# A change to a kernel

A Trainium2 kernel in Tile for eight cores. Each change is traced through the code before it is run; then its result is given, and at the end why.

## The inputs

From the reference program:

~~~python
kernel_name = 'mk_flamingo_gated_d1_seqx_r4_f5d297'
~~~

The reference program's inputs, by name, type and shape, before any split over the cores:

~~~text
x: bfloat16 [4, 512, 512]
ctx_512: bfloat16 [4, 512, 128]
g_xattn: bfloat16 [1]
g_ffn: bfloat16 [1]
L0_xattn_W: bfloat16 [1, 256]
L0_xattn_b: bfloat16 [1]
L0_ffn_w1: bfloat16 [1408, 512]
L0_ffn_w2: bfloat16 [1408, 512]
L0_ffn_w3: bfloat16 [512, 1408]
~~~

## The kernel

This version passes the check below.

~~~python
from concourse import bass, mybir
from concourse.replica_groups import get_cc_xor_peer_info
ACT = mybir.ActivationFunctionType
OP = mybir.AluOpType
AX = mybir.AxisListType
BF = mybir.dt.bfloat16
F32 = mybir.dt.float32
F16 = mybir.dt.float16
I16 = mybir.dt.int16
P = 128
D = 512
H = 1408
NJ = 11
NW = 1408 * 512
MAGIC = 1536.0
def input_shard_spec():
    return {
        "x": (("core_a", "core_b"), "hbm", None),
        "ctx_512": (("core_a", "core_b"), None, None),
        "L0_ffn_w1": (("core_a", "core_b", "hbm"), None),
        "L0_ffn_w2": (("core_a", "core_b", "hbm"), None),
        "L0_ffn_w3": (("core_a", "core_b", "hbm"), None),
    }
def kernel(tc, ins, outs):
    nc = tc.nc
    V, S, G, T, SP = nc.vector, nc.scalar, nc.gpsimd, nc.tensor, nc.sync
    out = outs[0]
    out_rows = out.rearrange("b s d -> (b s) d")
    groups = [list(range(8))]
    cgroups = [(0, 4), (4, 8), (8, 11)]
    from contextlib import ExitStack
    with ExitStack() as es:
        sb = es.enter_context(tc.sbuf_pool(name="sb", bufs=1))
        ps = es.enter_context(tc.psum_pool(name="ps", bufs=1))
        def st(shape, dt, name):
            return sb.tile(shape, dt, name=name)
        def dep(frm, to):
            tc.add_manual_dep(
                frm.ins, to.ins.name,
                mybir.DependencyInfo(mybir.DependencyClass.Sync, mybir.DependencyReason.DATA), reason="order",
            )
        xb = st([P, 2, D], BF, "xb")
        xv = ins["x"][0].rearrange("(t p) d -> p t d", p=P)
        ctxn = st([P, 4, P], BF, "ctxn")
        wn = [st([88, 2, D], BF, f"wn{i}") for i in range(2)]
        w3n = st([64, H], BF, "w3n")
        gsb = st([P, 3], BF, "gsb")
        wcol = st([P, 2], BF, "wcol")
        def bc1(nm):
            return ins[nm].rearrange("(a o) -> a o", a=1).partition_broadcast(P)
        for i in range(2):
            SP.dma_start(out=wn[i][:], in_=ins[f"L0_ffn_w{i + 1}"].rearrange("(a p) d -> p a d", p=88))
        SP.dma_start(out=w3n[:], in_=ins["L0_ffn_w3"][:, :])
        SP.dma_start(out=ctxn[:], in_=ins["ctx_512"][0].rearrange("(q p) c -> p q c", p=P))
        SP.dma_start(out=wcol[:], in_=ins["L0_xattn_W"][0].rearrange("(c p) -> p c", p=P))
        SP.dma_start(out=xb[:, 0, :], in_=xv[:, 0, :])
        SP.dma_start(out=gsb[:, 1:2], in_=bc1("g_xattn"))
        SP.dma_start(out=gsb[:, 0:1], in_=bc1("L0_xattn_b"))
        SP.dma_start(out=xb[:, 1, :], in_=xv[:, 1, :])
        G.dma_start(out=gsb[:, 2:3], in_=bc1("g_ffn"))
        E_ = mybir.EngineType
        es.enter_context(tc.manual_schedule(engines={E_.PE, E_.DVE, E_.Activation, E_.Pool}))
        onesb = st([P, 512], BF, "onesb")
        V.memset(onesb[:], 1.0)
        idb = st([P, P], BF, "idb")
        G.affine_select(idb[:], onesb[:, 0:P], pattern=[[1, P]], compare_op=OP.is_equal, fill=0.0, base=0, channel_multiplier=-1)
        warm = st([P, 2], F32, "warm")
        S.activation(warm[:, 0:1], onesb[:, 0:1], ACT.Silu)
        ones = st([P, P], F32, "ones")
        V.memset(ones[:], 1.0)
        nhalf = st([P, 1], F32, "nhalf")
        V.memset(nhalf[:], -0.5)
        nmag = st([P, 1], F32, "nmag")
        V.memset(nmag[:], -MAGIC)
        idh = st([P, P], F16, "idh")
        wsum = st([P, 4], F32, "wsum")
        V.memset(wsum[:], 0.0)
        part = st([1, 4], F32, "part")
        V.memset(part[:], 0.0)
        onesn = st([1, P], F32, "onesn")
        V.memset(onesn[:], 1.0 / NW)
        sm = ps.tile([P, 512], F32, name="sm", tag="sm")
        def warmup(n):
            for i in range(n):
                T.matmul(sm[:, 64:512], onesb[:, 0:P], onesb[:, 0:448], start=True, stop=True)
        every = st([1, 8, 4], F32, "every")
        w1all = [st([P, 8, 4, 88], BF, f"w1all{a}") for a in range(2)]
        w2all = [st([P, 8, 4, 88], BF, f"w2all{a}") for a in range(2)]
        w3all = st([P, 8, NJ, 64], BF, "w3all")
        recv = [st([P, 7, n], BF, f"recv{i}") for i, n in enumerate((512, 256, 256))]
        cc = es.enter_context(
            tc.collective(
                replica_groups=groups,
                shared_outs=[every[:], w1all[0][:], w1all[1][:], w2all[0][:], w2all[1][:], w3all[:]] + [r[:] for r in recv],
                sems=9,
            )
        )
        pidG = G.partition_id()
        hm = st([P, 2], F32, "hm")
        G.memset(hm[:], 0.0)
        G.memset(hm[:, bass.ds(pidG % 2, 1)], 1.0)
        c = st([P, 2, D], F32, "c")
        xq = st([P, 2, D], F16, "xq")
        xT = st([P, 2, 4, P], BF, "xT")
        stt = st([P, 2, 6], F32, "stt")
        mv = st([P, 2, 2], F32, "mv")
        rr = st([P, 2], F32, "rr")
        xc = st([P, 2, D], F32, "xc")
        sc_ = st([P, 2, D], F32, "sc_")
        mx = st([P, 2], F32, "mx")
        isx = st([P, 2], F32, "isx")
        ss = st([P, 2], F32, "ss")
        nk = st([P, 2], F32, "nk")
        nk2 = st([P, 2], F32, "nk2")
        junk = st([P, D], F32, "junk")
        s12 = st([P, 2, 2], F32, "s12")
        fl2 = st([P, 2], F32, "fl2")
        kk = st([P, 2], F32, "kk")
        wm = st([P, 4], F32, "wm")
        ws = st([P, 4], F32, "ws")
        tg = st([P, 2], F32, "tg")
        k3 = st([P, 1], F32, "k3")
        k4 = st([P, 1], F32, "k4")
        k3d = st([P, 1], F32, "k3d")
        th = st([P, 2, D], F32, "th")
        thm = st([P, 2], F32, "thm")
        c1k = st([P, 2, D], F32, "c1k")
        wr = [st([P, 2, 352], BF, f"wr{i}") for i in range(2)]
        w3r = st([P, NJ * 64], BF, "w3r")
        wq = [st([P, 2, 352], BF, f"wq{i}") for i in range(2)]
        w3q = st([P, NJ * 64], BF, "w3q")
        wi = es.enter_context(tc.sbuf_pool(name="wi", bufs=4))
        def c1_(t):
            return slice(t, t + 1)
        def bn(t):
            V.bn_stats(stt[:, t, :], xb[:, t, :])
        def aggr(t):
            c1 = c1_(t)
            V.bn_aggr(mv[:, t, :], stt[:, t, :])
        def aggr2(t):
            c1 = c1_(t)
            V.tensor_scalar(rr[:, c1], mv[:, t, 1:2], 1e-5, None, op0=OP.add)
            G.tensor_tensor(rr[:, c1], rr[:, c1], nhalf[:], op=OP.pow)
        def rr2(t):
            c1 = c1_(t)
            V.tensor_scalar(rr[:, c1], rr[:, c1], k4[:], 1.0, op0=OP.mult, op1=OP.add)
        def rr3(t):
            c1 = c1_(t)
            V.tensor_scalar(nk2[:, c1], mv[:, t, 0:1], -1.0, rr[:, c1], op0=OP.mult, op1=OP.mult)
        def tanh(t):
            S.activation(th[:, t, :], psj[:], ACT.Tanh, bias=sib[:, t : t + 1], scale=0.5, accum_out=thm[:, t : t + 1])
        def shift(t):
            c1 = c1_(t)
            V.scalar_tensor_tensor(nk[:, c1], thm[:, c1], k3d[:], nk2[:, c1], op0=OP.mult, op1=OP.add)
        def xcenter(t):
            S.activation(xc[:, t, :], xb[:, t, :], ACT.Identity, scale=rr[:, t : t + 1], bias=nk[:, t : t + 1])
        def cadd(t):
            V.scalar_tensor_tensor(c[:, t, :], th[:, t, :], k3[:], xc[:, t, :], op0=OP.mult, op1=OP.add)
        def csq(t):
            S.activation(junk[:], c[:, t, :], ACT.Square, accum_out=ss[:, c1_(t)])
        def cmax(t):
            V.tensor_reduce(mx[:, c1_(t)], c[:, t, :], axis=AX.X, op=OP.max, apply_absolute_value=True)
        def xinv(t):
            c1 = c1_(t)
            V.tensor_scalar(mx[:, c1], mx[:, c1], 3.1622777e-11, 1.0 / 127.0, op0=OP.max, op1=OP.mult)
        def xinv2(t):
            c1 = c1_(t)
            V.reciprocal(isx[:, c1], mx[:, c1])
        def xquant(t):
            V.tensor_scalar(xq[:, t, :], c[:, t, :], isx[:, c1_(t)], MAGIC, op0=OP.mult, op1=OP.add)
            tp = ps.tile([P, 1024], F16, name="b", tag="b", bufs=7)
            for k in range(4):
                T.transpose(tp[:, k * P : (k + 1) * P], xq[:, t, k * P : (k + 1) * P], idh[:])
            return tp
        def xevac(t, tp, eng):
            dst = xT[:, t].rearrange("p k m -> p (k m)")
            if eng is V:
                V.tensor_scalar(dst, tp[:, 0:512], MAGIC, None, op0=OP.subtract)
            else:
                S.activation(dst, tp[:, 0:512], ACT.Identity, bias=nmag[:])
        def xrms(t):
            c1 = c1_(t)
            V.tensor_scalar(ss[:, c1], ss[:, c1], (1.0 + 1e-6) / D, 1e-11, op0=OP.mult, op1=OP.add)
            G.tensor_tensor(ss[:, c1], ss[:, c1], nhalf[:], op=OP.pow)
        def xscales(t):
            c1 = c1_(t)
            V.tensor_scalar(s12[:, t, :], wm[:, 0:2], ss[:, c1], mx[:, c1], op0=OP.mult, op1=OP.mult)
        def xtail(t):
            c1 = c1_(t)
            V.reciprocal(fl2[:, c1], s12[:, t, 1:2])
            V.tensor_scalar(fl2[:, c1], fl2[:, c1], 1e-8, None, op0=OP.mult)
            V.scalar_tensor_tensor(kk[:, c1], thm[:, c1], k3d[:], mv[:, t, 0:1], op0=OP.mult, op1=OP.subtract)
            V.tensor_scalar(kk[:, c1], kk[:, c1], -1.0, k3[:], op0=OP.mult, op1=OP.add)
            V.tensor_tensor(s22[:, c1], s12[:, t, 1:2], s12[:, t, 1:2], op=OP.mult)
            G.tensor_scalar(c1k[:, t, :], c[:, t, :], kk[:, c1], 1.0, op0=OP.add, op1=OP.mult)
        def wquant(src, dst, sc, n):
            q = wi.tile([P, 1024], I16, name="q", tag="q")
            V.tensor_scalar(q[:, 0:n], src, sc, None, op0=OP.mult)
            V.tensor_scalar(dst, q[:, 0:n], 1.0, -1.0, op0=OP.min, op1=OP.max)
        gate = st([P, 2, H], F32, "gate")
        av = st([P, 2, H], F32, "av")
        amx = st([P, 2, 4], F32, "amx")
        asq = st([P, 2, 4], F32, "asq")
        junk2 = st([P, 8, 88], F32, "junk2")
        def uview(tile_, t, a, q):
            return tile_[:, t, :].rearrange("p (r a i) -> p a r i", a=2, i=88)[:, a, 4 * q : 4 * q + 4, :]
        def half_mm(t, wall, q):
            pu = ps.tile([P, 512], F32, name="b", tag="b", bufs=7)
            pv = pu[:, 0:352].rearrange("p (r i) -> p r i", r=4)
            for k in range(4):
                T.matmul(pv, xT[:, t, k, :], wall[:, 4 * q : 4 * q + 4, k, :], start=(k == 0), stop=(k == 3))
            return pv
        def gmm(t, a, q):
            pv = half_mm(t, w1all[a], q)
            S.activation(uview(gate, t, a, q), pv, ACT.Silu, scale=s12[:, t, 0:1])
        def umm(t, a, q):
            pv = half_mm(t, w2all[a], q)
            V.tensor_tensor(uview(av, t, a, q), pv, uview(gate, t, a, q), op=OP.mult)
        def umax(t, a, q):
            g = 2 * a + q
            V.tensor_reduce(amx[:, t, g : g + 1], uview(av, t, a, q), axis=AX.XY, op=OP.max, apply_absolute_value=True)
        def usq(t, a, q):
            g = 2 * a + q
            S.activation(junk2[:, 0:4, :], uview(av, t, a, q), ACT.Square, accum_out=asq[:, t, g : g + 1])
        am = st([P, 2], F32, "am")
        ia = st([P, 2], F32, "ia")
        sa = st([P, 2], F32, "sa")
        yy = st([P, 2], F32, "yy")
        aq = st([P, 2, H], F16, "aq")
        aT = st([P, 2, NJ, P], BF, "aT")
        ob = st([P, 2, D], BF, "ob")
        s22 = st([P, 2], F32, "s22")
        def mpre(t):
            c1 = c1_(t)
            V.tensor_reduce(am[:, c1], amx[:, t, 0:3], axis=AX.X, op=OP.max)
            V.tensor_scalar(am[:, c1], am[:, c1], fl2[:, c1], None, op0=OP.max)
        def mscale(t):
            c1 = c1_(t)
            V.tensor_scalar(am[:, c1], amx[:, t, 3:4], am[:, c1], 1.0 / 127.0, op0=OP.max, op1=OP.mult)
            V.reciprocal(ia[:, c1], am[:, c1])
        def mquant(t, gi, eng):
            a, b = cgroups[gi]
            sl = slice(a * P, b * P)
            eng.tensor_scalar(aq[:, t, sl], av[:, t, sl], ia[:, c1_(t)], MAGIC, op0=OP.mult, op1=OP.add)
        def mtr(t, gi):
            a, b = cgroups[gi]
            tp = ps.tile([P, 1024], F16, name="b", tag="b", bufs=7)
            for j in range(a, b):
                T.transpose(tp[:, (j - a) * P : (j - a + 1) * P], aq[:, t, j * P : (j + 1) * P], idh[:])
            return tp
        def mevac(t, gi, tp, eng):
            a, b = cgroups[gi]
            n = (b - a) * P
            dst = aT[:, t, a:b].rearrange("p j m -> p (j m)")
            if eng is V:
                V.tensor_scalar(dst, tp[:, 0:n], MAGIC, None, op0=OP.subtract)
            else:
                S.activation(dst, tp[:, 0:n], ACT.Identity, bias=nmag[:])
        def mout(t):
            c1 = c1_(t)
            V.tensor_reduce(sa[:, c1], asq[:, t, :], axis=AX.X, op=OP.add)
            V.tensor_scalar(sa[:, c1], sa[:, c1], s22[:, c1], 1.0 / H, op0=OP.mult, op1=OP.mult)
            V.tensor_scalar(sa[:, c1], sa[:, c1], 1e-6, None, op0=OP.add)
            G.tensor_tensor(sa[:, c1], sa[:, c1], nhalf[:], op=OP.pow)
        def myy(t):
            c1 = c1_(t)
            V.tensor_scalar(yy[:, c1], am[:, c1], s12[:, t, 1:2], wm[:, 2:3], op0=OP.mult, op1=OP.mult)
            V.tensor_scalar(yy[:, c1], yy[:, c1], sa[:, c1], tg[:, 1:2], op0=OP.mult, op1=OP.mult)
        s3 = {}
        def stage3mm(t, gi, h=None):
            rs = slice(0, 8) if h is None else slice(4 * h, 4 * h + 4)
            if gi == 0:
                s3[t, h] = ps.tile([P, 512], F32, name="b", tag="b", bufs=7)
            w = 512 if h is None else 256
            a, b = cgroups[gi]
            for j in range(a, b):
                T.matmul(
                    s3[t, h][:, 0:w].rearrange("p (r d) -> p r d", d=64), aT[:, t, j, :], w3all[:, rs, j, :],
                    start=(j == 0), stop=(j == NJ - 1),
                )
        def fin(t, h=None):
            cs = slice(0, 512) if h is None else slice(256 * h, 256 * h + 256)
            V.scalar_tensor_tensor(
                ob[:, t, cs], s3[t, h][:, 0 : cs.stop - cs.start], yy[:, c1_(t)], c1k[:, t, cs], op0=OP.mult, op1=OP.add
            )
        def gather(i, t, c0, c1):
            rv = recv[i]
            for arm in tc.SwitchCoreId([mybir.EngineType.Pool, mybir.EngineType.SP], n=256):
                me = arm.logical % 8
                if me != 0:
                    peer = get_cc_xor_peer_info(arm.logical, me, node_id_4=arm.node_id_4)
                    cc.remote_dma(
                        rv[:, me - 1, :], ob[:, t, c0:c1], remote_sem=cc.sems[6 + i],
                        pid=peer.peer_pid, routing_id=peer.peer_routing_id, dma_engine_mask=peer.peer_dma_mask,
                    )
                else:
                    cc.wait_entry_barrier(synchronizes=[])
                    total = 0
                    for r in range(1, 8):
                        back = get_cc_xor_peer_info(arm.logical + r, r, node_id_4=arm.node_id_4)
                        total += bin(back.peer_dma_mask).count("1")
                    SP.dma_start(out=out_rows[t * P : (t + 1) * P, c0:c1], in_=ob[:, t, c0:c1])
                    cc.wait_inc(cc.sems[6 + i], total, acquire=[rv[:]])
                    dst = out_rows.rearrange("(r h p) d -> p r h d", r=8, h=2)
                    SP.dma_start(out=dst[:, 1:8, t, c0:c1], in_=rv[:])
        def tile_tp(dt=BF):
            return ps.tile([P, 1024], dt, name="b", tag="b", bufs=7)
        def w12_tr(i):
            tp = tile_tp()
            for a in range(2):
                for k in range(4):
                    o = a * 352 + k * 88
                    T.transpose(tp[:, o : o + 88], wn[i][:, a, k * P : (k + 1) * P], idb[0:88, 0:88])
            return tp
        qa = {}
        def wq1(i, a):
            qa[i, a] = q = wi.tile([P, 1024], I16, name="q", tag="q")
            V.tensor_scalar(q[:, 0:352], wr[i][:, a, :], ws[:, i : i + 1], None, op0=OP.mult)
        def wq2(i, a):
            V.tensor_scalar(wq[i][:, a, :], qa[i, a][:, 0:352], 1.0, -1.0, op0=OP.min, op1=OP.max)
        def wsend(i, a):
            dst = (w1all, w2all)[i][a]
            sem = cc.sems[1 + 2 * i + a]
            n = cc.remote_dma_broadcast_einops(
                dst[:].rearrange("p r k i -> p r (k i)"), wq[i][:, a, :], remote_sem=sem, repeat="R p f -> S p R f"
            )
            cc.wait_inc(sem, n, acquire=[dst[:]])
        V.tensor_copy(idh[:], idb[:])
        wjunk = st([P, 1024], BF, "wjunk")
        t1 = w12_tr(0)
        S.activation(wjunk[0:88, :], wn[0][:].rearrange("p a d -> p (a d)"), ACT.Abs, accum_out=wsum[0:88, 0:1])
        V.tensor_reduce(wsum[0:88, 1:2], wn[1][:], axis=AX.XY, op=OP.add, apply_absolute_value=True)
        t2 = w12_tr(1)
        S.activation(wjunk[0:64, 0:896], w3n[:, 0:896], ACT.Abs, accum_out=wsum[0:64, 2:3])
        V.tensor_reduce(wsum[0:64, 3:4], w3n[:, 896:1408], axis=AX.X, op=OP.add, apply_absolute_value=True)
        S.activation(wr[0][:].rearrange("p a f -> p (a f)"), t1[:, 0:704], ACT.Copy)
        wjb = st([P, P], BF, "wjb")
        wcm = st([P, 2], BF, "wcm")
        G.tensor_scalar(wjb[:], onesb[:, 0:P], wcol[:, 1:2], 0.0, op0=OP.mult, op1=OP.add)
        G.tensor_scalar(wcm[:], hm[:], wcol[:, 0:1], 0.0, op0=OP.mult, op1=OP.add)
        ct = tile_tp()
        for q in range(4):
            T.transpose(ct[:, q * P : (q + 1) * P], ctxn[:, q, :], idb[:])
        T.matmul(sm[0:1, 0:4], ones[:, 0:1], wsum[:], start=True, stop=True)
        V.tensor_copy(part[:], sm[0:1, 0:4])
        inc = cc.remote_dma_broadcast_einops(every[:], part[:], remote_sem=cc.sems[0], repeat="R p f -> S p R f")
        cc.wait_inc(cc.sems[0], inc, acquire=[every[:]])
        ctT = st([P, 4 * P], BF, "ctT")
        V.tensor_copy(ctT[:], ct[:, 0 : 4 * P])
        S.activation(tg[:, 0:1], gsb[:, 1:2], ACT.Tanh)
        sib = st([P, 2], F32, "sib")
        for t in range(2):
            for h in range(2):
                T.matmul(
                    sm[:, 8 + t : 9 + t], ctT[:, (2 * h + t) * P : (2 * h + t + 1) * P], wcm[:, h : h + 1],
                    start=(h == 0), stop=(h == 1),
                )
        psj = ps.tile([P, 512], F32, name="b", tag="b", bufs=7)
        T.matmul(psj[:], wjb[:], ctT[:], start=True, stop=True)
        S.activation(wr[1][:].rearrange("p a f -> p (a f)"), t2[:, 0:704], ACT.Copy)
        bn(0)
        V.tensor_scalar(sib[:], sm[:, 8:10], gsb[:, 0:1], 0.5, op0=OP.add, op1=OP.mult)
        aggr(0)
        V.tensor_scalar(k3[:], tg[:, 0:1], 0.3, None, op0=OP.mult)
        V.tensor_scalar(k4[:], tg[:, 0:1], 0.4, None, op0=OP.mult)
        aggr2(0)
        tanh(0)
        V.tensor_scalar(k3d[:], tg[:, 0:1], -0.3 / D, None, op0=OP.mult)
        bn(1)
        T.matmul(sm[:, 16:48], onesn[:], every[:].rearrange("p r f -> p (r f)"), start=True, stop=True)
        V.tensor_reduce(wm[:], sm[:, 16:48].rearrange("p (r f) -> p f r", r=8), axis=AX.X, op=OP.add)
        aggr(1)
        tanh(1)
        V.tensor_tensor(wm[:, 2:3], wm[:, 2:3], wm[:, 3:4], op=OP.add)
        aggr2(1)
        V.tensor_scalar(wm[:], wm[:], 1e-5, None, op0=OP.max)
        rr2(0)
        V.reciprocal(ws[:], wm[:])
        rr3(0)
        wq1(0, 0)
        shift(0)
        wq2(0, 0)
        wsend(0, 0)
        t3 = tile_tp()
        for j in range(NJ):
            T.transpose(t3[:, j * 64 : (j + 1) * 64], w3n[:, j * P : (j + 1) * P], idb[0:64, 0:64])
        xcenter(0)
        rr2(1)
        wq1(1, 0)
        rr3(1)
        wq2(1, 0)
        shift(1)
        wsend(1, 0)
        xcenter(1)
        cadd(0)
        csq(0)
        cmax(0)
        warmup(9)
        xinv(0)
        xrms(0)
        xinv2(0)
        wq1(0, 1)
        tx0 = xquant(0)
        wq2(0, 1)
        warmup(6)
        wsend(0, 1)
        cadd(1)
        xevac(0, tx0, S)
        xscales(0)
        S.activation(w3r[:], t3[:, 0 : NJ * 64], ACT.Copy)
        csq(1)
        cmax(1)
        gmm(0, 0, 0)
        wq1(1, 1)
        xinv(1)
        wq2(1, 1)
        wsend(1, 1)
        xinv2(1)
        xrms(1)
        gmm(0, 0, 1)
        tx1 = xquant(1)
        w3i = wi.tile([P, 1024], I16, name="q", tag="q")
        V.tensor_scalar(w3i[:, 0 : NJ * 64], w3r[:], ws[:, 2:3], None, op0=OP.mult)
        V.tensor_scalar(w3q[:], w3i[:, 0 : NJ * 64], 1.0, -1.0, op0=OP.min, op1=OP.max)
        xevac(1, tx1, V)
        i3 = cc.remote_dma_broadcast_einops(
            w3all[:].rearrange("p r j d -> p r (j d)"), w3q[:], remote_sem=cc.sems[5], repeat="R p f -> S p R f"
        )
        cc.wait_inc(cc.sems[5], i3, acquire=[w3all[:]])
        xscales(1)
        umm(0, 0, 0)
        umax(0, 0, 0)
        umm(0, 0, 1)
        umax(0, 0, 1)
        xtail(0)
        gmm(1, 0, 0)
        usq(0, 0, 0)
        gmm(1, 0, 1)
        usq(0, 0, 1)
        gmm(0, 1, 0)
        xtail(1)
        gmm(0, 1, 1)
        S.activation(tg[:, 1:2], gsb[:, 2:3], ACT.Tanh)
        umm(0, 1, 0)
        usq(0, 1, 0)
        umax(0, 1, 0)
        umm(0, 1, 1)
        mpre(0)
        umax(0, 1, 1)
        usq(0, 1, 1)
        mscale(0)
        mquant(0, 0, V)
        mquant(0, 2, G)
        mquant(0, 1, V)
        umm(1, 0, 0)
        umax(1, 0, 0)
        umm(1, 0, 1)
        umax(1, 0, 1)
        mout(0)
        gmm(1, 1, 0)
        gmm(1, 1, 1)
        usq(1, 0, 0)
        usq(1, 0, 1)
        umm(1, 1, 0)
        umax(1, 1, 0)
        ta = [mtr(0, 0)]
        mevac(0, 0, ta[0], S)
        ta.append(mtr(0, 1))
        mevac(0, 1, ta[1], S)
        ta.append(mtr(0, 2))
        mevac(0, 2, ta[2], S)
        umm(1, 1, 1)
        usq(1, 1, 0)
        mpre(1)
        umax(1, 1, 1)
        usq(1, 1, 1)
        mscale(1)
        for gi in range(3):
            stage3mm(0, gi)
        mquant(1, 0, V)
        mquant(1, 2, G)
        mquant(1, 1, V)
        mout(1)
        myy(0)
        tb = [mtr(1, 0)]
        mevac(1, 0, tb[0], S)
        tb.append(mtr(1, 1))
        mevac(1, 1, tb[1], V)
        tb.append(mtr(1, 2))
        mevac(1, 2, tb[2], S)
        fin(0)
        gather(0, 0, 0, 512)
        myy(1)
        for gi in range(3):
            stage3mm(1, gi, 0)
        for gi in range(3):
            stage3mm(1, gi, 1)
        fin(1, 0)
        gather(1, 1, 0, 256)
        fin(1, 1)
        gather(2, 1, 256, 512)
~~~

## The check

Each version is built for the chip and then run in the instruction-level simulator with its race detector on. The run must end, and the outputs must be finite and agree with the reference within bounds. A version can fail by a data race, a semaphore race, a deadlock, NaN or inf, wrong values, a read of memory that it has not written, or a refusal by the build. The simulator fills memory that was never written with NaN and refuses most reads of bytes that still belong to an earlier tile. Tile gives a tile its slot at its first write; tiles of one tag take their slots in the order in which the code first writes them, while other ready work may be reordered; a deadlock over slots is found when the kernel is built.

## Change 1, to the kernel above

~~~diff
--- before.py
+++ after.py
@@ -72,6 +72,8 @@
         V.memset(nhalf[:], -0.5)
         nmag = st([P, 1], F32, "nmag")
         V.memset(nmag[:], -MAGIC)
+        mag = st([P, 1], F32, "mag")
+        V.memset(mag[:], MAGIC)
         idh = st([P, P], F16, "idh")
         wsum = st([P, 4], F32, "wsum")
         V.memset(wsum[:], 0.0)
@@ -213,9 +215,9 @@
         def gmm(t, a, q):
             pv = half_mm(t, w1all[a], q)
             S.activation(uview(gate, t, a, q), pv, ACT.Silu, scale=s12[:, t, 0:1])
-        def umm(t, a, q):
+        def umm(t, a, q, eng=V):
             pv = half_mm(t, w2all[a], q)
-            V.tensor_tensor(uview(av, t, a, q), pv, uview(gate, t, a, q), op=OP.mult)
+            eng.tensor_tensor(uview(av, t, a, q), pv, uview(gate, t, a, q), op=OP.mult)
         def umax(t, a, q):
             g = 2 * a + q
             V.tensor_reduce(amx[:, t, g : g + 1], uview(av, t, a, q), axis=AX.XY, op=OP.max, apply_absolute_value=True)
@@ -237,11 +239,17 @@
         def mscale(t):
             c1 = c1_(t)
             V.tensor_scalar(am[:, c1], amx[:, t, 3:4], am[:, c1], 1.0 / 127.0, op0=OP.max, op1=OP.mult)
-            V.reciprocal(ia[:, c1], am[:, c1])
+            if t == 0:
+                V.reciprocal(ia[:, c1], am[:, c1])
         def mquant(t, gi, eng):
             a, b = cgroups[gi]
             sl = slice(a * P, b * P)
-            eng.tensor_scalar(aq[:, t, sl], av[:, t, sl], ia[:, c1_(t)], MAGIC, op0=OP.mult, op1=OP.add)
+            if eng is S:
+                S.activation(aq[:, t, sl], av[:, t, sl], ACT.Identity, scale=ia[:, c1_(t)], bias=mag[:])
+            elif t == 0:
+                eng.tensor_scalar(aq[:, t, sl], av[:, t, sl], ia[:, c1_(t)], MAGIC, op0=OP.mult, op1=OP.add)
+            else:
+                eng.tensor_scalar(aq[:, t, sl], av[:, t, sl], am[:, c1_(t)], MAGIC, op0=OP.divide, op1=OP.add)
         def mtr(t, gi):
             a, b = cgroups[gi]
             tp = ps.tile([P, 1024], F16, name="b", tag="b", bufs=7)
@@ -429,61 +437,62 @@
         cc.wait_inc(cc.sems[5], i3, acquire=[w3all[:]])
         xscales(1)
         umm(0, 0, 0)
+        umm(0, 0, 1)
         umax(0, 0, 0)
-        umm(0, 0, 1)
         umax(0, 0, 1)
-        xtail(0)
         gmm(1, 0, 0)
         usq(0, 0, 0)
-        gmm(1, 0, 1)
+        gmm(0, 1, 0)
+        gmm(0, 1, 1)
         usq(0, 0, 1)
-        gmm(0, 1, 0)
+        S.activation(tg[:, 1:2], gsb[:, 2:3], ACT.Tanh)
+        xtail(0)
         xtail(1)
-        gmm(0, 1, 1)
-        S.activation(tg[:, 1:2], gsb[:, 2:3], ACT.Tanh)
         umm(0, 1, 0)
+        umax(0, 1, 0)
         usq(0, 1, 0)
-        umax(0, 1, 0)
         umm(0, 1, 1)
         mpre(0)
         umax(0, 1, 1)
+        gmm(1, 0, 1)
         usq(0, 1, 1)
         mscale(0)
-        mquant(0, 0, V)
+        mquant(0, 0, S)
         mquant(0, 2, G)
         mquant(0, 1, V)
         umm(1, 0, 0)
+        umm(1, 0, 1)
         umax(1, 0, 0)
-        umm(1, 0, 1)
         umax(1, 0, 1)
-        mout(0)
         gmm(1, 1, 0)
         gmm(1, 1, 1)
-        usq(1, 0, 0)
-        usq(1, 0, 1)
-        umm(1, 1, 0)
-        umax(1, 1, 0)
         ta = [mtr(0, 0)]
         mevac(0, 0, ta[0], S)
         ta.append(mtr(0, 1))
         mevac(0, 1, ta[1], S)
         ta.append(mtr(0, 2))
         mevac(0, 2, ta[2], S)
+        mout(0)
+        umm(1, 1, 0)
         umm(1, 1, 1)
-        usq(1, 1, 0)
+        umax(1, 1, 0)
         mpre(1)
         umax(1, 1, 1)
+        mscale(1)
+        usq(1, 0, 0)
+        usq(1, 0, 1)
+        usq(1, 1, 0)
         usq(1, 1, 1)
-        mscale(1)
-        for gi in range(3):
-            stage3mm(0, gi)
+        stage3mm(0, 0)
+        stage3mm(0, 1)
         mquant(1, 0, V)
         mquant(1, 2, G)
         mquant(1, 1, V)
-        mout(1)
         myy(0)
         tb = [mtr(1, 0)]
         mevac(1, 0, tb[0], S)
+        stage3mm(0, 2)
+        mout(1)
         tb.append(mtr(1, 1))
         mevac(1, 1, tb[1], V)
         tb.append(mtr(1, 2))
~~~

### Trace

1. The hunks in order.
 - `mag`: a new [P,1] F32 SBUF tile, V memset to 1536.
 - `umm`: gains `eng=V`.
 - `mscale`: `reciprocal` into `ia` only for t == 0.
 - `mquant`: an S branch (Identity, scale `ia`, bias `mag`); for t == 1, `divide` by `am` on V or G.
 - Main sequence: `umm`, `umax`, `usq`, `gmm`, `xtail`, `mout`, `mscale`, `stage3mm` and the Tanh into `tg[:, 1:2]` are reordered. Touched: PSUM tag "b" (7 slots), `gate`, `av`, `amx`, `asq`, `am`, `aq`, `s22`, `fl2`, `c1k`. No semaphore line changes.

2. `mag`. `V.memset(mag[:], MAGIC)` stands near the top, long before `mquant(0, 0, S)`. The bias is a [P,1] F32 SBUF operand, the same form as `bias=nmag[:]`. The growth is one small tile.

3. `umm(..., eng=V)`. Could an engine without PSUM access receive `pv`? Every call is `umm(t, a, q)` with three arguments, so the engine stays V, with one PSUM input and one SBUF input. The Trainium skill's PSUM page allows VectorE one tensor input from PSUM. Closed.

4. The S branch. `S.activation(aq[:, t, sl], av[:, t, sl], ACT.Identity, scale=ia[:, c1_(t)], bias=mag[:])` computes av*ia + 1536 in fp32 and writes F16. |av*ia| is at most about 127, so the values lie in 1409..1663, where F16 spacing is 1, and the write rounds to an integer. The ScalarE page gives the affine as one fused multiply-add; the DVE form has an extra rounding in fp32. The two can differ only when a value sits at a tie within fp32 error, a single quantisation step. `ia[:, 0:1]` is written by the t == 0 reciprocal in `mscale(0)`, on the preceding line. `mag` holds finite 1536, and `mevac` subtracts the same constant. Closed.

5. `ia[:, 1:2]` is no longer written. Who reads it? The S branch is called only as `mquant(0, 0, S)`; the calls with t == 1 are `(1,0,V)`, `(1,2,G)`, `(1,1,V)`, and these take the last branch with `am[:, c1_(t)]`. `myy` reads `am`, not `ia`. No unwritten read.

6. The divide branch. `mscale(1)` leaves am = max(amx)*1/127, so av/am + 1536 equals the former product up to rounding. The operand order is input over scalar. Can am be 0? `mpre` takes the maximum with `fl2`, 1e-8 over a positive scale, so the divisor is positive and |av/am| stays at or below about 127. All operands are SBUF F32, with one pointer scalar and one immediate; the output is F16, columns 0:512, 512:1024 and 1024:1408. Legality of `divide` in tensor_scalar: the VectorE page names hardware divide ALU ops, used for Reciprocal. For G it does not list them; Pool is a set of programmable cores and already runs `pow` here. The Trainium skill does not say whether the build refuses `divide` on Pool, so a small doubt stays open.

7. Order for t = 0. New sequence: umm000, umm001, umax000, umax001, gmm100, usq000, gmm010, gmm011, usq001, Tanh, xtail0, xtail1, umm010, umax010, usq010, umm011, mpre0, umax011, gmm101, usq011, mscale0.
 - `mpre(0)` reads `amx[:, 0, 0:3]`, written by umax000, umax001 and umax010, all earlier; `fl2[:, 0:1]` by xtail0, earlier.
 - `mscale(0)` reads `amx[:, 0, 3:4]` from umax011, the call two places before `usq(0, 1, 1)`.
 - `xtail(1)` needs `s12[:, 1]` from `xscales(1)`, before all of these.
 - umm010 and umm011 read `gate` from gmm010 and gmm011, earlier.
 - `mout(0)` reads the four `asq[:, 0, :]`; usq000, 001, 010 and 011 precede it. Good.

8. Order for t = 1. umm100 reads `gate` from gmm100, umm101 from gmm101, which moved late but still stands before `mscale(0)`. umm110 and umm111 follow gmm110 and gmm111. `mpre(1)` has umax100, 101 and 110 before it; `mscale(1)` has umax111. `mout(1)` comes after usq100, 101, 110 and 111. `myy(0)` follows `mout(0)` and the Tanh; `myy(1)` follows `mout(1)`. Every read has its writer earlier in the trace, so Tile records the edge.

9. Slots of tag "b", in first-write order: 1 t1, 2 t2, 3 ct, 4 psj, 5 t3, 6 tx0, 7 gmm000, 8 gmm001, 9 tx1, 10 umm000, 11 umm001, 12 gmm100, 13 gmm010, 14 gmm011, 15 umm010, 16 umm011, 17 gmm101, 18 umm100, 19 umm101, 20 gmm110, 21 gmm111, 22–24 ta, 25 umm110, 26 umm111, 27 s3[0], 28–30 tb, 31 and 32 s3[1].
 Does any tile wait for a reader that lies behind itself? Tile 8 needs t1, read by the S copy to `wr[0]`, earlier. Tile 12 needs tx0, read by S in `xevac(0, tx0, S)`, earlier. Tile 18 needs 11, read by V in umm001. Tile 25 needs 18, read in umm100. The long holder is 27, released by `fin(0)`; 28, 29 and 30 take the places of 21, 22 and 23, whose S readers stand earlier. Tiles 31 and 32 come after `fin(0)`. One `sm` bank plus seven makes eight.

10. Could the in-order engines form a cycle? S at `mquant(0, 0, S)` waits for V's `mscale(0)`; V there needs umm011, which needs S's gmm011, already ahead on S. PE at ta[0] waits for S; ta[1] for V's `mquant(0, 1, V)`; ta[2] for G's `mquant(0, 2, G)`, behind only the two `c1k` operations, which need `kk` from the xtails. V then reaches umm100, whose matmuls come before ta on PE. All edges point backward in program order, slot releases included, so no cycle exists.

11. `stage3mm(0, 2)` now follows `tb[0]`. Do the transposes break the open group in s3[0]? The PSUM page says that a 1- or 2-byte transpose clears the bits of its own bank and quadrants; tb[0] is tile 28, in another bank than 27. j = 0..7 run first, start at j = 0; j = 8..10 later, stop at 10, with nothing between them writing bank 27. `aT[:, 0, 8:11]` comes from `mevac(0, 2)`, earlier. `fin(0)` reads after. The sum is whole.

12. WAR and waits. `junk2` is written on S alone; `aq[:, 0]` and `aq[:, 1]` are disjoint. `am[:, 1:2]` has no writer after `mscale(1)`. The `wait_inc` lines and the sends of the weights all stand before the reordered block, so acquired tiles `w1all[0]`, `w1all[1]`, `w2all[0]`, `w2all[1]` and `w3all` keep their edges. The gathers are unchanged.

13. Weighing. The riskiest new access is the t == 1 `divide`, above all `mquant(1, 2, G)`; values are closed by `mscale(1)` and the `fl2` floor, while its legality on Pool remains a small possible refusal. The moved accumulation is closed by tile 28 having its own bank. No certain fault was found, so a pass is expected.

Verdict before the run: it passes the check (chance of passing: 85 in 100).

### Result

The version was refused by the build.

~~~text
AssertionError: tensor_scalar on nc.gpsimd: op0=divide and op1=add must each be one of bypass, add, subtract, mult, max, min, is_equal, is_gt, is_ge, is_le, is_lt, the Pool engine's TENSOR_SCALAR op set (neuron-cc: NCC_IXCG966 "Instruction engine check failed (Pool)"; a bit-vector op pair is a Vector-engine-only form there, NCC_IBIR766). not_equal and the bit-vector ops run on nc.vector.tensor_scalar; divide, pow, mod and abs_max on neither engine's tensor_scalar
~~~

## Trying a fix

The message refuses `op0=divide` with `op1=add` in a `tensor_scalar` on `nc.gpsimd`. The added last branch of `mquant` issues that pair for t == 1; `mquant(1, 2, G)` is the call on Pool. Step 6 doubted this call alone, but the message's last line puts `divide` on neither engine's `tensor_scalar`, so `mquant(1, 0, V)` and `mquant(1, 1, V)` carry the same slip. The existing `pow` on G is a `tensor_tensor` and proves nothing here. A repair has to supply 1/am for t == 1 and multiply by it, since `mult` and `add` are in the printed set. `mscale` is the place: `V.reciprocal` must run for both t, because `ia[:, 1:2]` otherwise stays unwritten. Moving only the G call to V would leave a refused operation.

~~~diff
--- before.py
+++ after.py
@@ -240,6 +240,5 @@
             c1 = c1_(t)
             V.tensor_scalar(am[:, c1], amx[:, t, 3:4], am[:, c1], 1.0 / 127.0, op0=OP.max, op1=OP.mult)
-            if t == 0:
-                V.reciprocal(ia[:, c1], am[:, c1])
+            V.reciprocal(ia[:, c1], am[:, c1])
         def mquant(t, gi, eng):
             a, b = cgroups[gi]
@@ -247,8 +246,6 @@
             if eng is S:
                 S.activation(aq[:, t, sl], av[:, t, sl], ACT.Identity, scale=ia[:, c1_(t)], bias=mag[:])
-            elif t == 0:
+            else:
                 eng.tensor_scalar(aq[:, t, sl], av[:, t, sl], ia[:, c1_(t)], MAGIC, op0=OP.mult, op1=OP.add)
-            else:
-                eng.tensor_scalar(aq[:, t, sl], av[:, t, sl], am[:, c1_(t)], MAGIC, op0=OP.divide, op1=OP.add)
         def mtr(t, gi):
             a, b = cgroups[gi]
~~~

No `divide` remains, and the `mult`/`add` form on V and G is the one that the passing kernel used. `mscale(1)` writes `ia[:, 1:2]` before all three t == 1 calls. The S quantisation, `mag` and the new order stay. At most three of the seven "b" slots are held around `tb`, and their readers precede the reuse. What could still show is an ordering fault that the refusal hid; none is visible, so a pass is likely. Chance of passing: 93 in 100.

The patched version passed the check.

The run confirms that the build accepts the patched `mquant` and that the reordered program passes; it was not run on a chip. The patch cures the fault and gives up the dropped reciprocal for t == 1. The forecast's "At most three of the seven "b" slots" is false: `s3[0, None]` stays held until `fin(0)`, and the three `tb` tiles can be held beside it, four in all.

## Why change 1 failed

`tensor_scalar` accepts a fixed set of ALU ops on each engine, and both ops of the pair must be in it; the rule comes from the build's message. Before the change, `V.reciprocal` made the inverse for both t and `mquant` used only `mult` and `add`, which kept these lines inside the set. `mquant(1, 0, V)` stands before the refused call, so the run itself shows no refusal of the form on V; that rests on the message's wording.

On a chip. The build refuses this version, so no program exists and nothing reaches a chip.

The trace in hindsight. Step 6 named the right call and left it as a small doubt. It had leaned on two weak supports. The hardware divide ops on the VectorE page serve Reciprocal, which says nothing about the op set that `tensor_scalar` accepts. The kernel's Pool `pow` is `G.tensor_tensor(rr[:, c1], rr[:, c1], nhalf[:], op=OP.pow)`, a different instruction, so it cannot stand in for a `tensor_scalar`.

The printed code held a hint: every `G.tensor_scalar` in the passing kernel uses only mult and add, `pow` always goes through `G.tensor_tensor`, and division by a computed value is always `V.reciprocal` followed by mult. The divide was the one new ALU op in the diff and deserved more weight than step 13 gave it. Step 6 also took `divide` on V as supported, which the message's wording contradicts. The ordering, slot and accumulation steps do not bear on this refusal; the patched version keeps the new order and passes.

To carry over. When a change puts a new ALU op into `tensor_scalar`, check it against the op set of that instruction on that engine: the same engine's `tensor_tensor` accepting `pow`, or hardware divide serving `reciprocal`, shows nothing about `divide` there.
